# A change to a kernel

A Trainium2 kernel in Tile for eight cores. Each change is traced through the code before it is run; then its result is given, and at the end why.

## The inputs

From the reference program:

~~~python
kernel_name = 'mk_cond_seq_d2_seqx_r2_52c14e'
~~~

The reference program's inputs, by name, type and shape, before any split over the cores:

~~~text
x: bfloat16 [8, 512, 512]
cond_1024: bfloat16 [8, 512]
L0_cond_g1: bfloat16 [512]
L0_cond_w_ada1: bfloat16 [1024, 512]
L0_cond_b_ada1: bfloat16 [1024]
L0_cond_w_qkv: bfloat16 [1536, 512]
L0_cond_b_qkv: bfloat16 [1536]
L0_cond_w_proj: bfloat16 [512, 512]
L0_cond_b_proj: bfloat16 [512]
L0_cond_g2: bfloat16 [512]
L0_cond_w_ada2: bfloat16 [1024, 512]
L0_cond_b_ada2: bfloat16 [1024]
L0_cond_w_fc1: bfloat16 [2048, 512]
L0_cond_b_fc1: bfloat16 [2048]
L0_cond_w_fc2: bfloat16 [512, 2048]
L0_cond_b_fc2: bfloat16 [512]
L1_cond_norm1_w: bfloat16 [512]
L1_cond_film1_w: bfloat16 [512, 1024]
L1_cond_film1_b: bfloat16 [1024]
L1_cond_q_w: bfloat16 [512, 512]
L1_cond_q_b: bfloat16 [512]
L1_cond_k_w: bfloat16 [512, 512]
L1_cond_k_b: bfloat16 [512]
L1_cond_v_w: bfloat16 [512, 512]
L1_cond_v_b: bfloat16 [512]
L1_cond_proj_w: bfloat16 [512, 512]
L1_cond_proj_b: bfloat16 [512]
L1_cond_norm2_w: bfloat16 [512]
L1_cond_film2_w: bfloat16 [512, 1024]
L1_cond_film2_b: bfloat16 [1024]
L1_cond_mlp_w1: bfloat16 [512, 2048]
L1_cond_mlp_b1: bfloat16 [2048]
L1_cond_mlp_w2: bfloat16 [2048, 512]
L1_cond_mlp_b2: bfloat16 [512]
~~~

## The kernel

This version passes the check below. Parts that the changes do not touch are left out, as marked.

~~~python
from contextlib import ExitStack
from concourse import mybir
import concourse.bass as bass
from concourse.libnrt import PhysicalAddress, get_dma_mask_from_physical, logical_to_physical_core_id
from concourse.kernels.custom_comms.operand import DstId, remote_transfer
AF = mybir.ActivationFunctionType
ALU = mybir.AluOpType
AX = mybir.AxisListType
BF = mybir.dt.bfloat16
F16 = mybir.dt.float16
F32 = mybir.dt.float32
I16 = mybir.dt.int16
ALL8 = ("core_a", "core_b", "hbm")
AB = ("core_a", "core_b")
GROUPS = [list(range(8))]
def input_shard_spec():
    return {
        "x": (ALL8, None, None),
        "L0_cond_w_ada1": (ALL8, None),
        "L0_cond_b_ada1": (ALL8,),
        "L0_cond_w_ada2": (ALL8, None),
        "L0_cond_b_ada2": (ALL8,),
# ... lines 23 to 36 left out
def kernel(tc, ins, outs):
    nc = tc.nc
    out = outs[0]
    V, S, G, T = nc.vector, nc.scalar, nc.gpsimd, nc.tensor
    ET = mybir.EngineType
    L0 = lambda n: ins["L0_cond_" + n]
    L1 = lambda n: ins["L1_cond_" + n]
    with ExitStack() as es:
        es.enter_context(tc.manual_schedule())
# ... lines 46 to 50 left out
        gp = es.enter_context(tc.psum_pool(name="gp", bufs=2))
        att = ExitStack()
        ap_ = att.enter_context(tc.psum_pool(name="ap", bufs=2))
        op_ = att.enter_context(tc.psum_pool(name="op", bufs=1))
        res = es.enter_context(tc.sbuf_pool(name="res", bufs=10, reuse_waits="tile"))
# ... lines 56 to 58 left out
        def gps(dt=F32, n=512):
            return gp.tile([128, n], dt, name="g", tag="g")
        def load(eng, pool, shape, nm, ap):
            t = pool.tile(shape, BF, name=nm)
            eng.dma_start(out=t[:], in_=ap)
            return t
# ... lines 65 to 72 left out
        def brow(nm, ap):
            return load(nc.sync, cp, [128, 512], nm, ap.partition_broadcast(128))
        def after(dma, inst):
            tc.add_manual_dep(dma.ins, inst.ins.name,
                              mybir.DependencyInfo(mybir.DependencyClass.Sync, mybir.DependencyReason.DATA),
                              reason="keep bulk loads behind a small exchange")
        idb = cp.tile([128, 128], BF, name="idb")
        idf = cp.tile([128, 128], F32, name="idf")
        idh = cp.tile([128, 128], F16, name="idh")
        onf = cp.tile([128, 128], F32, name="onf")
        onbb = cp.tile([128, 128], BF, name="onbb")
# ... lines 84 to 91 left out
        cnt = cp.tile([1, 6], F32, name="cnt")
        for i, n in enumerate((1024 * 512, 1536 * 512, 1024 * 512, 512 * 512, 2048 * 512, 2048 * 512)):
            V.memset(cnt[:, i:i + 1], 1.0 / n)
        mhalf = cp.tile([128, 4], F32, name="mhalf")
        V.memset(mhalf[:], -0.5)
        m1536 = cp.tile([128, 1], F32, name="m1536")
        V.memset(m1536[:], -1536.0)
        p1536 = cp.tile([128, 1], F32, name="p1536")
        V.memset(p1536[:], 1536.0)
        selz = cp.tile([128, 4, 32], BF, name="selz")
# ... lines 102 to 104 left out
        bmask = cp.tile([128, 4, 16], BF, name="bmask")
# ... lines 106 to 109 left out
        def rstd_of(ss, n):
            ms = sp.tile([128, 4], F32, name="ms", tag="ms")
            G.tensor_scalar(out=ms[:, :n], in0=ss, scalar1=1e-6, scalar2=None, op0=ALU.add)
            rs = sp.tile([128, 4], F32, name="rstd", tag="rstd")
            G.tensor_tensor(out=rs[:, :n], in0=ms[:, :n], in1=mhalf[:, :n], op=ALU.pow)
            return rs
        def transpose4(src, dst, eng, pool=None):
            ps = (pool or gps)(BF)
            for k in range(4):
                T.transpose(ps[:, 128 * k:128 * k + 128], src[:, 128 * k:128 * k + 128], idb[:])
            v = ps[:].rearrange("p (k c) -> p k c", c=128)
            if eng is S:
                S.activation(dst, v, AF.Copy)
            else:
                V.tensor_copy(dst, v)
        x1a = cp.tile([1, 8, 2], F32, name="x1a")
        x1b = cp.tile([1, 8, 4], F32, name="x1b")
        e1r = st.tile([1, 8, 128], BF, name="e1r")
        e2r = cp.tile([1, 8, 640], BF, name="e2r")
        w1_ = wp.tile([128, 8192], BF, name="w1", tag="w1")
        qkvT = w1_[:, 0:6144].rearrange("p (r f) -> p r f", r=8)
        projT = w1_[:, 6144:8192].rearrange("p (r f) -> p r f", r=8)
        fc1T = wp.tile([128, 8, 1024], BF, name="fc1T", tag="w2")
        fc2T = wp.tile([128, 8, 1024], BF, name="fc2T", tag="w3")
        aw = wp.tile([128, 8, 520], BF, name="aw")
        xdT = rp.tile([128, 4, 512], BF, name="xdT", tag="b")
        turn = [0]
        def sps(dt=F32, n=512):
            turn[0] += 1
            pool, tag = ((ap_, "sc"), (op_, "po"), (ap_, "sc"), (op_, "pz"))[turn[0] % 4]
            return pool.tile([128, n], dt, name="sps", tag=tag)
        cstack = ExitStack()
# ... lines 142 to 146 left out
        with ss_:
            def share(dst, src, i, acq, **kw):
                kw = kw or dict(repeat="R p f -> S p R f")
                inc = cc.remote_dma_broadcast_einops(dst, src, remote_sem=cc.sems[i], **kw)
                cc.wait_inc(cc.sems[i], inc, acquire=[acq])
            junk = st.tile([128, 1024], BF, name="junk")
            acc = st.tile([128, 2], F32, name="acc")
            accb = st.tile([128, 4], F32, name="accb")
            def sums(a, c0, n, dst, i):
                ps = sps()
                T.matmul(ps[0:1, 0:n], onf[:, 0:1], a[:, 0:n], start=True, stop=True)
                x = st.tile([1, 4], F32, name="x1s%d" % i)
                r = V.tensor_tensor(out=x[:, 0:n], in0=ps[0:1, 0:n], in1=cnt[:, c0:c0 + n], op=ALU.mult)
                share(dst[:], x[:, 0:n], i, dst[:])
                return r
            V.tensor_reduce(out=acc[:, 0:1], in_=wa1[:], axis=AX.X, op=ALU.add, apply_absolute_value=True)
            S.activation(junk[:, 0:768], wqkv[:], AF.Abs, accum_out=acc[:, 1:2])
            cm = st.tile([8, 4], F32, name="cm")
# ... lines 165 to 168 left out
            xt = rp.tile([128, 4, 512], BF, name="xt")
# ... lines 170 to 178 left out
            wpj = s2.tile([128, 4, 256], BF, name="wpj")
# ... lines 180 to 182 left out
            stg = cp.tile([56, 128], BF, name="stg")
# ... lines 184 to 197 left out
            cqh = st.tile([8, 512], F16, name="cqh")
            cq = st.tile([8, 512], BF, name="cq")
            V.tensor_scalar(out=cqh[:], in0=cc_[:], scalar1=cm[:, 2:3], scalar2=1536.0, op0=ALU.mult, op1=ALU.add)
            V.tensor_scalar(out=cq[:], in0=cqh[:], scalar1=1536.0, scalar2=cm[:, 1:2], op0=ALU.subtract, op1=ALU.mult)
            cT = s2.tile([128, 2, 4, 8], BF, name="cT")
# ... lines 203 to 212 left out
            def scales(xr, n, nm):
                ps = sps()
                T.matmul(ps[:, 0:8 * n], onf[0:1, :], xr[:].rearrange("p r f -> p (r f)"), start=True, stop=True)
                isw = cp.tile([128, n], F32, name="isw" + nm)
                sw = cp.tile([128, n], F32, name="sw" + nm)
                V.tensor_reduce(out=isw[:], in_=ps[:, 0:8 * n].rearrange("p (r f) -> p f r", r=8), axis=AX.X,
                                op=ALU.add)
                V.tensor_scalar(out=isw[:], in0=isw[:], scalar1=1e-5, scalar2=None, op0=ALU.max)
                V.reciprocal(sw[:], isw[:])
                return isw, sw
            def tern(w, sc, n, nm, pool=st):
                y = pool.tile([128, n], F16, name="y" + nm)
                V.tensor_scalar(out=y[:], in0=w[:], scalar1=sc, scalar2=1536.0, op0=ALU.mult, op1=ALU.add)
                V.tensor_scalar(out=y[:], in0=y[:], scalar1=1537.0, scalar2=1535.0, op0=ALU.min, op1=ALU.max)
                return y
            def tpost(y, nb):
                ps = sps(F16, 1024)
                for j in range(nb):
                    T.transpose(ps[:, 128 * j:128 * j + 128], y[:, 128 * j:128 * j + 128], idh[:])
                return ps
            def tpevac(ps, nb, dst, eng):
                v = ps[:, 0:128 * nb].rearrange("p (j c) -> p j c", c=128)
                if eng is V:
                    V.tensor_scalar(out=dst, in0=v, scalar1=1536.0, scalar2=None, op0=ALU.subtract)
                else:
                    S.activation(dst, v, AF.Identity, bias=m1536[:, 0:1])
            ssx = st.tile([128, 4], F32, name="ssx")
            for t in range(4):
                S.activation(junk[:, 0:512], xt[:, t], AF.Square, scale=512 ** -0.5, accum_out=ssx[:, t:t + 1])
            rx = rstd_of(ssx[:], 4)
            xn = rp.tile([128, 4, 512], BF, name="xn", tag="a")
            for t in (3, 0, 1, 2):
                S.activation(xn[:, t], xt[:, t], AF.Copy, scale=rx[:, t:t + 1])
            iswa, swa = scales(x1a, 2, "a")
            a1T = st.tile([128, 4, 128], BF, name="a1T")
# ... lines 248 to 253 left out
            e1 = st.tile([8, 128], BF, name="e1")
# ... lines 255 to 257 left out
            qkvS = st.tile([128, 768], BF, name="qkvS")
# ... lines 259 to 265 left out
            def tpb(srcs, nm):
                ps = sps(BF, 1024)
                for j, s in enumerate(srcs):
                    T.transpose(ps[:, 128 * j:128 * j + 128], s, idb[:])
                r = s2.tile([128, 128 * len(srcs)], BF, name=nm)
                S.activation(r[:], ps[:, 0:128 * len(srcs)], AF.Copy)
                return r
            blk = lambda w, k: w[:, 128 * k:128 * k + 128]
            wqT = tpb([blk(wq, k) for k in range(4)], "wqT")
            wvT = tpb([blk(wv, k) for k in range(4)], "wvT")
            iswb, swb = scales(x1b, 4, "b")
            projS = st.tile([128, 256], BF, name="projS")
            ypr = tern(wpr, swb[:, 1:2], 256, "pr")
            ppr = tpost(ypr, 2)
            ya2 = tern(wa2, swb[:, 0:1], 512, "a2")
            def modrows(er, gb, nm, pool, eng):
                ps = pool()
                T.matmul(ps[:], onb[0:1, :], er[:, 0:4, 0:128], start=True, stop=True)
                a = cp.tile([128, 512], BF, name="modA" + nm)
# ... lines 285 to 287 left out
                b = cp.tile([128, 512], BF, name="modB" + nm)
                if eng is S:
                    S.activation(b[:], ps[:], AF.Copy)
                else:
                    V.tensor_copy(b[:], ps[:])
                return a, b
            yf1 = tern(wf1, swb[:, 2:3], 1024, "f1")
            A1, B1 = modrows(e1r, g1b, "1", gps, S)
            xm = [wk_.tile([128, 512], BF, name="xm", tag="xm", bufs=4) for _ in range(4)]
            mq = [sp.tile([128, 3, 2], F32, name="mq", tag="mq") for _ in range(2)]
            ym = [None] * 4
            def mul_a(t, E=V):
                E.tensor_tensor(out=xm[t][:], in0=xn[:, t], in1=A1[:], op=ALU.mult)
            def add_b(t, E=V):
                E.tensor_tensor(out=xm[t][:], in0=xm[t][:], in1=B1[:], op=ALU.add)
# ... lines 303 to 306 left out
            fc1S = rp.tile([128, 1024], BF, name="fc1S", tag="f0")
# ... lines 308 to 310 left out
            a2T = s2.tile([128, 4, 128], BF, name="a2T")
# ... lines 312 to 315 left out
            vec = cp.tile([128, 56], F32, name="vec")
            vqb = cp.tile([128, 8], BF, name="vqb")
            pe2 = ap_.tile([128, 1024], F32, name="pe2", tag="sc")
            paw = ap_.tile([128, 1024], F32, name="paw", tag="sc")
            def columns():
                V.tensor_copy(vec[:], pvec[:, 0:56])
                V.tensor_copy(vqb[:], pvec[:, 48:56])
                vrep = s2.tile([128, 4, 8], BF, name="vrep")
                V.tensor_copy(vrep[:], vqb[:, 4:8].unsqueeze(2).to_broadcast([128, 4, 8]))
                for t in range(2):
                    for k in range(4):
                        T.matmul(paw[:, 256 + t:257 + t], wkT[:, 256 * k + 128 * t:256 * k + 128 * t + 128], vqb[:, k:k + 1],
                                 start=(k == 0), stop=(k == 3))
                for k in range(4):
                    T.matmul(pe2[0:8, 512:768], vrep[:, k], wpj[:, k], start=(k == 0), stop=(k == 3))
# ... lines 331 to 338 left out
                T.matmul(paw[:, 0:256], blk(wqT, k), wkT[:, 256 * k:256 * k + 256], start=(k == 0), stop=(k == 3))
            def amax(t):
                V.tensor_reduce(out=mq[t // 2][:, 0, t % 2:t % 2 + 1], in_=xm[t][:], axis=AX.X, op=ALU.max,
                                apply_absolute_value=True)
            def step(p):
                V.tensor_scalar(out=mq[p][:, 1], in0=mq[p][:, 0], scalar1=1e-5, scalar2=1.0 / 127, op0=ALU.max,
                                op1=ALU.mult)
            def inv(p):
                V.reciprocal(mq[p][:, 2], mq[p][:, 1])
                for t in (2 * p, 2 * p + 1):
                    ym[t] = wk_.tile([128, 512], F16, name="qy", tag="qy", bufs=3)
                    S.activation(ym[t][:], xm[t][:], AF.Identity, scale=mq[p][:, 2, t % 2:t % 2 + 1], bias=p1536[:, 0:1])
            xqs = [None] * 4
            def finq(t):
                xq = xqs[t] = wk_.tile([128, 512], BF, name="xq", tag="xq", bufs=3)
                V.tensor_scalar(out=xq[:], in0=ym[t][:], scalar1=1536.0, scalar2=mq[t // 2][:, 1, t % 2:t % 2 + 1],
                                op0=ALU.subtract, op1=ALU.mult)
            def fint(t, eng):
                transpose4(xqs[t][:], xdT[:, :, 128 * t:128 * t + 128], eng)
            mul_a(0)
            mul_a(1)
            add_b(0)
            add_b(1)
            amax(0)
            amax(1)
            step(0)
            mul_a(2)
            inv(0)
            add_b(2)
            columns()
            amax(2)
            amax(3)
            step(1)
            inv(1)
            finq(0)
            finq(1)
            fint(0, V)
            finq(2)
            fint(1, V)
            finq(3)
            fint(2, S)
            fint(3, S)
            WQ = qkvT.rearrange("p (k h) c -> p k (h c)", h=2)
            WP = projT.rearrange("p (k h) c -> p k (h c)", h=2)
            qT = rp.tile([128, 4, 512], BF, name="qT", tag="c")
            kT = rp.tile([128, 4, 512], BF, name="kT", tag="d")
            vv = rp.tile([128, 4, 512], BF, name="vv", tag="e")
            isa = lambda i: iswa[:, i:i + 1]
            isb = lambda i: iswb[:, i:i + 1]
            def proj_q(g, hf):
                tk = slice(256 * hf, 256 * hf + 256)
                ps = gps(n=256)
                for k in range(4):
                    T.matmul(ps[:], WQ[:, k, 128 * g:128 * g + 128], xdT[:, k, tk], start=(k == 0), stop=(k == 3))
                V.tensor_scalar(out=qT[:, g, tk], in0=ps[:], scalar1=isa(1), scalar2=col("bqk", g), op0=ALU.mult,
                                op1=ALU.add)
            def proj_k(g):
                ps = gps()
                for k in range(4):
                    T.matmul(ps[:], WQ[:, k, 512 + 128 * g:640 + 128 * g], xdT[:, k], start=(k == 0), stop=(k == 3))
                    if k == 1:
                        yield
                V.tensor_scalar(out=kT[:, g], in0=ps[:], scalar1=isa(1), scalar2=col("bqk", 4 + g), op0=ALU.mult,
                                op1=ALU.add)
            def proj_v(t, ps):
                for k in range(4):
                    T.matmul(ps[:], xdT[:, k, 128 * t:128 * t + 128], WQ[:, k, 1024:1536], start=(k == 0),
                             stop=(k == 3))
            def evac_v(t, ps):
                V.scalar_tensor_tensor(out=vv[:, t], in0=ps[:], scalar=isa(1), in1=bvb[:], op0=ALU.mult, op1=ALU.add)
            col = lambda nm, i: vec[:, rows[nm] + i:rows[nm] + i + 1]
            vps = [op_.tile([128, 512], F32, name="vps", tag=tg) for tg in ("po", "pz")]
            e2 = s2.tile([8, 640], BF, name="e2")
            aws = s2.tile([128, 520], BF, name="aws")
            V.memset(aws[:, 258:264], 0.0)
            proj_q(0, 0)
            V.tensor_tensor(out=e2[:, 128:256], in0=pe2[0:8, 128:256], in1=bb["fb1"][:], op=ALU.add)
            V.tensor_tensor(out=e2[:, 256:384], in0=pe2[0:8, 256:384], in1=bb["fb2"][:], op=ALU.add)
            V.tensor_tensor(out=e2[:, 384:640], in0=pe2[0:8, 512:768], in1=pbh[:], op=ALU.add)
            V.scalar_tensor_tensor(out=e2[:, 0:128], in0=pe2[0:8, 0:128], scalar=iswb[0:8, 0:1], in1=bb["ba2"][:],
                                   op0=ALU.mult, op1=ALU.add)
            share(e2r[:], e2[:], 5, e2r[:], rearrange="R (S p) f -> S p R f")
            S.activation(aws[:, 0:258], paw[:, 0:258], AF.Copy)
            S.activation(aws[:, 264:520], paw[:, 512:768], AF.Copy)
            share(aw[:], aws[:], 7, aw[:])
            for _ in proj_k(0):
                pass
            proj_v(0, vps[0])
            evac_v(0, vps[0])
        def values2():
            proj_v(1, vps[1])
            evac_v(1, vps[1])
            for t in (2, 3):
                ps = gps()
                proj_v(t, ps)
                evac_v(t, ps)
                yield
        yf2 = s2.tile([128, 1024], F16, name="yf2")
        G.tensor_scalar(out=yf2[:], in0=wf2[:], scalar1=swb[:, 3:4], scalar2=1536.0, op0=ALU.mult, op1=ALU.add)
        G.tensor_scalar(out=yf2[:], in0=yf2[:], scalar1=1535.0, scalar2=1537.0, op0=ALU.max, op1=ALU.min)
        def share_fc2():
            fc2S = s2.tile([128, 2, 512], BF, name="fc2S")
            ps = gps(F16, 1024)
            for j in range(8):
                T.transpose(ps[:, 128 * j:128 * j + 128], yf2[:, 128 * j:128 * j + 128], idh[:])
            tpevac(ps, 8, fc2S[:].rearrange("p k (c j) -> p j k c", j=4), S)
            share(fc2T[:], fc2S[:].rearrange("p k f -> p (k f)"), 8, fc2T[:])
        e2b = cp.tile([128, 8, 128], BF, name="e2b")
        bvp = cp.tile([128, 512], BF, name="bvp")
        A2 = cp.tile([128, 512], BF, name="modA2")
        B2 = e2b[:, 4:8].rearrange("p r c -> p (r c)")
        ucol = cp.tile([128, 4], F32, name="ucol")
        fcol = [cp.tile([128, 8], F32, name="fcol%d" % i) for i in range(2)]
        e2d = nc.dram_tensor("e2d", [8, 640], BF, kind="Internal").ap()
        nc.sync.dma_start(out=e2d[:, :], in_=e2r[0:1].rearrange("o r c -> (o r) c"))
        nc.sync.dma_start(out=e2b[:], in_=e2d[:, 0:128].partition_broadcast(128))
        nc.sync.dma_start(out=bvp[:].rearrange("p (r c) -> p r c", r=2), in_=e2d[0:2, 384:640].partition_broadcast(128))
        def second_rows():
            ps = gps()
            for i in range(2):
                for r in range(8):
                    T.matmul(ps[:, 8 * i + r:8 * i + r + 1], e2r[:, r, 128 + 128 * i:256 + 128 * i], onb[0:1, 0:1],
                             start=True, stop=True)
            yield
            for i, nm in ((0, "n1"), (1, "n2")):
                f = fcol[i]
                V.scalar_tensor_tensor(out=f[:, 0:4], in0=ps[:, 8 * i:8 * i + 4], scalar=1.0,
                                       in1=vec[:, rows[nm]:rows[nm] + 4], op0=ALU.add, op1=ALU.mult)
                V.tensor_copy(f[:, 4:8], ps[:, 8 * i + 4:8 * i + 8])
            yield
            V.scalar_tensor_tensor(out=A2[:], in0=e2b[:, 0:4].rearrange("p r c -> p (r c)"), scalar=1.0, in1=g2b[:],
                                   op0=ALU.add, op1=ALU.mult)
            V.tensor_copy(ucol[:].rearrange("p (h t) -> p h t", h=2), aw[:, 0:2, 256:258])
        late = {}
        def keep_warm(n):
            ps = gps()
            for _ in range(n):
                T.matmul(ps[:], idb[:], bvb[:], start=True, stop=True)
        oT = [rp.tile([128, 4, 256], BF, name="oT%d" % i, tag="f%d" % i) for i in range(2)]
        zs = [cp.tile([128, 256], BF, name="zs%d" % i) for i in range(2)]
        odT = rp.tile([128, 4, 512], BF, name="odT", tag="a")
        x1, x2, x3 = [None] * 4, [None] * 4, [None] * 4
        xdT2 = rp.tile([128, 4, 512], BF, name="xdT2", tag="b")
        SC0 = 32 ** -0.5
        def sumsq(xs):
            n = len(xs)
            ss = sp.tile([128, 2], F32, name="ss", tag="ss")
            for i, x in enumerate(xs):
                j = wk_.tile([128, 512], BF, name="sqj", tag="qj")
                S.activation(j[:], x[:], AF.Square, scale=512 ** -0.5, accum_out=ss[:, i:i + 1])
            return rstd_of(ss[:, 0:n], n)
        def quant2(xs, dsts):
            m = sp.tile([128, 3, 2], F32, name="q2", tag="q2")
            for i, x in enumerate(xs):
                V.tensor_reduce(out=m[:, 0, i:i + 1], in_=x[:], axis=AX.X, op=ALU.max, apply_absolute_value=True)
            V.tensor_scalar(out=m[:, 1], in0=m[:, 0], scalar1=1e-5, scalar2=1.0 / 127, op0=ALU.max, op1=ALU.mult)
            V.reciprocal(m[:, 2], m[:, 1])
            ys = []
            for i, x in enumerate(xs):
                y = wk_.tile([128, 512], F16, name="qy", tag="qy", bufs=3)
                V.tensor_scalar(out=y[:], in0=x[:], scalar1=m[:, 2, i:i + 1], scalar2=1536.0, op0=ALU.mult, op1=ALU.add)
                ys.append(y)
            for i, y in enumerate(ys):
                V.tensor_scalar(out=dsts[i][:], in0=y[:], scalar1=1536.0, scalar2=m[:, 1, i:i + 1], op0=ALU.subtract,
                                op1=ALU.mult)
        def attn_pair(hf, pool, E=V):
            ts = (2 * hf, 2 * hf + 1)
            tt = lambda t: slice(128 * t, 128 * t + 128)
            def t4(x):
                ps = pool(BF)
                for k in range(4):
                    T.transpose(ps[:, 128 * k:128 * k + 128], x[:, 128 * k:128 * k + 128], idb[:])
                return ps
            def evac(dst, pss):
                for t, ps in zip(ts, pss):
                    v = ps[:].rearrange("p (k c) -> p k c", c=128)
                    if E is S:
                        S.activation(dst[:, :, tt(t)], v, AF.Copy)
                    else:
                        V.tensor_copy(dst[:, :, tt(t)], v)
            pzs, xb = [], []
            for i, t in enumerate(ts):
                tk = slice(128 * i, 128 * i + 128)
                pz = pool(BF, 1024)
                T.transpose(pz[:, 512:640], zs[hf][:, tk], idb[:])
                for g in range(4):
                    T.transpose(pz[:, 128 * g:128 * g + 128], oT[hf][:, g, tk], idb[:])
                pzs.append(pz)
                x = res.tile([128, 512], F32, name="res", tag="res")
                G.tensor_tensor(out=x[:], in0=xt[:, t], in1=bpb[:], op=ALU.add)
                xb.append(x)
            yield
            rz = sp.tile([128, 2, 4, 4], F32, name="rz", tag="rz")
            ot = []
            for i in range(2):
                zv = pzs[i][:, 512:640].rearrange("p (h r) -> p r h", h=4)
                V.reciprocal(rz[:, i, :, 0:2], zv[:, 0:4, 2:4])
                V.reciprocal(rz[:, i, :, 2:4], zv[:, 0:4, 0:2])
            for i in range(2):
                o = wk_.tile([128, 512], BF, name="ot", tag="ot")
                V.tensor_tensor(out=o[:].rearrange("p (a d) -> p a d", d=32),
                                in0=pzs[i][:, 0:512].rearrange("p (a d) -> p a d", d=32),
                                in1=rz[:, i].rearrange("p g h -> p (g h)").unsqueeze(2).to_broadcast([128, 16, 32]),
                                op=ALU.mult)
                ot.append(o)
            yield
            oq = [wk_.tile([128, 512], BF, name="oq", tag="oq") for _ in ts]
            quant2(ot, oq)
            yield
            pss = [t4(oq[0])]
            yield
            pss.append(t4(oq[1]))
            yield
            evac(odT, pss)
            yield
            pss = []
            for t in ts:
                ps = pool()
                for k in range(4):
                    T.matmul(ps[:], odT[:, k, tt(t)], WP[:, k], start=(k == 0), stop=(k == 3))
                pss.append(ps)
                yield
            for i, t in enumerate(ts):
                x1[t] = res.tile([128, 512], F32, name="res", tag="res")
                V.scalar_tensor_tensor(out=x1[t][:], in0=pss[i][:], scalar=isb(1), in1=xb[i][:], op0=ALU.mult, op1=ALU.add)
            rs = sumsq([x1[t] for t in ts])
            yield
            xm = [wk_.tile([128, 512], BF, name="xm", tag="xm", bufs=4) for _ in ts]
            for i, t in enumerate(ts):
                V.scalar_tensor_tensor(out=xm[i][:], in0=x1[t][:], scalar=rs[:, i:i + 1], in1=A2[:], op0=ALU.mult,
                                       op1=ALU.mult)
                G.tensor_tensor(out=x1[t][:], in0=x1[t][:], in1=bf2b[:], op=ALU.add)
            for i in range(2):
                V.tensor_tensor(out=xm[i][:], in0=xm[i][:], in1=B2, op=ALU.add)
            xq = [wk_.tile([128, 512], BF, name="xq", tag="xq", bufs=3) for _ in ts]
            quant2(xm, xq)
            yield
            pss = [t4(xq[0])]
            yield
            pss.append(t4(xq[1]))
            yield
            evac(xdT2, pss)
        pp = att.enter_context(tc.sbuf_pool(name="pp", bufs=4, reuse_waits="tile"))
        fb = att.enter_context(tc.sbuf_pool(name="fb", bufs=1, reuse_waits="tile"))
        units = [(hf, g, kp, pr) for hf in range(2) for g in range(4) for kp in range(2) for pr in range(2)]
        P = {}
        def scores(e):
            hf, g, kp, pr = units[e]
            sc = ap_.tile([128, 2, 2, 256], F32, name="sc", tag="sc")
            for kt in range(2):
                for j in range(2):
                    h = 32 * (2 * pr + j)
                    k0 = 128 * (2 * kp + kt)
                    T.matmul(sc[:, j, kt], kT[h:h + 32, g, k0:k0 + 128], qT[h:h + 32, g, 256 * hf:256 * hf + 256],
                             start=True, stop=True)
            P[e] = pp.tile([128, 2, 2, 256], BF, name="pt", tag="pt")
            S.activation(P[e][:], sc[:], AF.Exp, scale=SC0)
        pacc = {}
        def av(e):
            hf, g, kp, pr = units[e]
            if kp == 0 and pr == 0:
                pacc["o"] = op_.tile([128, 256], F32, name="po", tag="po")
                if g == 0:
                    pacc["z"] = op_.tile([128, 256], F32, name="pz", tag="pz")
            po, pz = pacc["o"], pacc["z"]
            for k2 in range(2):
                kt = 2 * kp + k2
                for j in range(2):
                    h = 2 * pr + j
                    T.matmul(po[32 * h:32 * h + 32, :], vv[:, kt, 128 * g + 32 * h:128 * g + 32 * h + 32], P[e][:, j, k2],
                             start=(kt == 0), stop=(kt == 3))
                for j in range(2):
                    z = 32 * ((2 * pr + j + 2) % 4)
                    T.matmul(pz[z:z + 32, :], selz[:, g], P[e][:, j, k2], start=(kt == 0 and g == 0),
                             stop=(kt == 3 and g == 3))
            if (kp, pr) == (1, 1):
                S.activation(oT[hf][:, g], po[:], AF.Copy)
                if g == 3:
                    V.tensor_copy(zs[hf][:], pz[:])
        nrm = cp.tile([16, 4], F32, name="nrm")
        def norms(src, n, i, c):
            ps = gp.tile([16, 512], F32, name="g", tag="g")
            for g in range(4):
                T.matmul(ps[:, 0:n], bmask[:, g], sqs[src, g][:, c], start=(g == 0), stop=(g == 3))
            V.tensor_reduce(out=nrm[:, i:i + 1], in_=ps[:, 0:n], axis=AX.X, op=ALU.max)
        sqs = {}
        def square(src, g, c):
            if (src, g) not in sqs:
                sqs[src, g] = pp.tile([128, 512], BF, name="sq", tag="sq", bufs=8)
            G.tensor_tensor(out=sqs[src, g][:, c], in0=(qT, kT)[src][:, g, c], in1=(qT, kT)[src][:, g, c], op=ALU.mult)
        def guard_flag(hf):
            c = slice(256 * hf, 256 * hf + 256)
            norms(0, 256, 0, c)
            yield
            if hf == 0:
                norms(1, 512, 1, slice(0, 512))
                yield
            V.tensor_tensor(out=nrm[:, 2:3], in0=nrm[:, 0:1], in1=nrm[:, 1:2], op=ALU.mult)
            ps = gp.tile([1, 16], F32, name="g", tag="g")
            T.transpose(ps[:], nrm[:, 2:3], idf[0:16, 0:16])
            V.tensor_reduce(out=nrm[0:1, 3:4], in_=ps[:], axis=AX.X, op=ALU.max)
            flag = cp.tile([1, 1], mybir.dt.int32, name="flag%d" % hf)
            V.tensor_scalar(out=flag[:], in0=nrm[0:1, 3:4], scalar1=64.0 * 64.0 * 32.0, scalar2=None, op0=ALU.is_gt)
            late["flag", hf] = flag
        def true_max(hf):
            fl = nc.values_load(late["flag", hf][:], min_val=0, max_val=1,
                                skip_runtime_bounds_check_because="is_gt gives 0 or 1")
            flat = lambda t: t[:].rearrange("p g c -> p (g c)")
            with tc.If(fl > 0, preferred_fallthrough_block=False):
                V.memset(zs[hf][:], 1.0)
                with tc.For_i(0, 4) as g, tc.For_i(0, 2) as t:
                    qg = fb.tile([128, 128], BF, name="qg", tag="qg")
                    V.tensor_copy(qg[:], flat(qT)[:, bass.ds(g * 512 + t * 128 + 256 * hf, 128)])
                    kg = fb.tile([128, 512], BF, name="kg", tag="kg")
                    V.tensor_copy(kg[:], flat(kT)[:, bass.ds(g * 512, 512)])
                    vg = fb.tile([128, 4, 128], BF, name="vg", tag="vg")
                    V.tensor_copy(vg[:], vv[:, :, bass.ds(g * 128, 128)])
                    og = fb.tile([128, 128], BF, name="og", tag="og")
                    for h in range(4):
                        hp = slice(32 * h, 32 * h + 32)
                        ps = gps()
                        T.matmul(ps[:], qg[hp, :], kg[hp, :], start=True, stop=True)
                        m = fb.tile([128, 4], F32, name="fm", tag="fm")
                        V.tensor_reduce(out=m[:, 0:1], in_=ps[:], axis=AX.X, op=ALU.max)
                        V.tensor_scalar(out=m[:, 1:2], in0=m[:, 0:1], scalar1=-SC0, scalar2=None, op0=ALU.mult)
                        p = fb.tile([128, 512], BF, name="fp", tag="fp")
                        S.activation(p[:], ps[:], AF.Exp, bias=m[:, 1:2], scale=SC0, accum_out=m[:, 2:3])
                        V.reciprocal(m[:, 3:4], m[:, 2:3])
                        V.tensor_scalar(out=p[:], in0=p[:], scalar1=m[:, 3:4], scalar2=None, op0=ALU.mult)
                        pT = fb.tile([128, 4, 128], BF, name="fpT", tag="fpT")
                        transpose4(p[:], pT[:], V)
                        po = gps(n=128)
                        for kt in range(4):
                            T.matmul(po[hp, :], vg[:, kt, 32 * h:32 * h + 32], pT[:, kt], start=(kt == 0),
                                     stop=(kt == 3))
                        V.tensor_copy(og[hp, :], po[hp, :])
                    V.tensor_copy(flat(oT[hf])[:, bass.ds(g * 256 + t * 128, 128)], og[:])
        def seq(*fs):
            for f in fs:
                r = f()
                if r is not None:
                    yield from r
                yield
        qa, qb = slice(0, 256), slice(256, 512)
        rows2 = second_rows()
        gA, gB = guard_flag(0), guard_flag(1)
        oA, oB = attn_pair(0, gps), attn_pair(1, lambda *a: gps6(*a))
        def kproj(g):
            for _ in proj_k(g):
                pass
            square(1, g, slice(0, 512))
        def qproj(g, hf):
            proj_q(g, hf)
            square(0, g, (qa, qb)[hf])
        vals = values2()
        go_ = lambda g: (lambda: next(g, None))
        plan = {
            0: [go_(vals)], 1: [lambda: kproj(1)], 2: [lambda: qproj(1, 0), go_(vals)], 4: [lambda: kproj(2)],
            5: [lambda: qproj(2, 0)], 6: [go_(rows2)], 7: [go_(rows2)], 8: [lambda: kproj(3)], 9: [lambda: qproj(3, 0)],
            10: [go_(rows2)], 11: [go_(gA)], 12: [go_(gA)], 13: [go_(gA)], 14: [lambda: qproj(0, 1)],
            15: [lambda: qproj(1, 1), share_fc2],
            16: [lambda: qproj(2, 1)], 17: [go_(oA)], 18: [go_(oA), go_(oA), lambda: qproj(3, 1)],
            22: [go_(oA), go_(oA)], 23: [go_(oA), go_(gB)], 24: [go_(oA), go_(gB)], 25: [go_(oA), go_(oA)], 27: [go_(oA)],
            28: [lambda: keep_warm(2)], 29: [lambda: keep_warm(2)], 30: [lambda: keep_warm(2)],
        }
        n = len(units)
        scores(0)
        square(0, 0, qa)
        square(1, 0, slice(0, 512))
        for e in range(n):
            if e + 1 < n:
                scores(e + 1)
            for f in plan.get(e, ()):
                f()
            if e > 0:
                av(e - 1)
            if e == 16:
                for _ in rows2:
                    pass
                cstack.close()
                true_max(0)
        av(n - 1)
        for f in (gB, oA):
            for _ in f:
                pass
        keep_warm(3)
        true_max(1)
        att.close()
        g6 = es.enter_context(tc.psum_pool(name="g6", bufs=6, reuse_waits="tile"))
        hp_ = es.enter_context(tc.sbuf_pool(name="hp", bufs=1, reuse_waits="tile"))
        def gps6(dt=F32, n=512):
            return g6.tile([128, n], dt, name="g6", tag="g6")
        F1 = fc1T[:].rearrange("p (k h) c -> p k (h c)", h=2)
        F2 = fc2T[:].rearrange("p r (k c) -> p (r k) c", k=2)
        hT = [None, None]
        hm = [None, None]
        trs = [None, None]
        def fc(hf, W, src, bias, scale, absmax):
            tk = slice(256 * hf, 256 * hf + 256)
            hT[hf] = hp_.tile([128, 16, 256], BF, name="hT", tag="hT%d" % hf)
            if absmax:
                trs[hf] = hp_.tile([128, 4, 256], BF, name="tr", tag="tr", bufs=2)
            for j in range(16):
                ps = gps6(n=256)
                for k in range(4):
                    T.matmul(ps[:], W[:, k, 128 * j:128 * j + 128], src[:, k, tk], start=(k == 0), stop=(k == 3))
                if scale is None:
                    S.activation(hT[hf][:, j], ps[:], AF.Gelu, bias=col(bias, j))
                else:
                    S.activation(hT[hf][:, j], ps[:], AF.Gelu, bias=col(bias, j), scale=scale)
                yield
        def habs(hf, c):
            ab = trs[hf]
            if c > 0:
                ab = hp_.tile([128, 4, 256], BF, name="ab", tag="ab", bufs=2)
            V.tensor_scalar(out=ab[:].bitcast(I16), in0=hT[hf][:, 4 * c:4 * c + 4].bitcast(I16), scalar1=0x7FFF,
                            scalar2=None, op0=ALU.bitwise_and)
            if c > 0:
                V.tensor_tensor(out=trs[hf][:], in0=trs[hf][:], in1=ab[:], op=ALU.max)
        def hquant(hf):
            tr = trs[hf]
            for n in (2, 1):
                V.tensor_tensor(out=tr[:, 0:n], in0=tr[:, 0:n], in1=tr[:, n:2 * n], op=ALU.max)
            yield
            ps = gps(BF, 256)
            for i in range(2):
                T.transpose(ps[:, 128 * i:128 * i + 128], tr[:, 0, 128 * i:128 * i + 128], idb[:])
            yield
            m = hm[hf] = sp.tile([128, 8], F32, name="hm", tag="hm")
            V.tensor_reduce(out=m[:, 0:2], in_=ps[:].rearrange("p (i c) -> p i c", c=128), axis=AX.X, op=ALU.max)
            V.tensor_scalar(out=m[:, 2:4], in0=m[:, 0:2], scalar1=1e-5, scalar2=1.0 / 127, op0=ALU.max, op1=ALU.mult)
            V.reciprocal(m[:, 4:6], m[:, 2:4])
            sq = sp.tile([128, 2], BF, name="hs", tag="hs")
            V.tensor_copy(sq[:], m[:, 4:6])
            dg = [wk_.tile([128, 128], BF, name="dg", tag="dg") for _ in range(2)]
            for i in range(2):
                V.tensor_scalar(out=dg[i][:], in0=idb[:], scalar1=sq[:, i:i + 1], scalar2=None, op0=ALU.mult)
            yield
            ps = gps(n=256)
            for i in range(2):
                T.matmul(ps[:, 128 * i:128 * i + 128], onbb[:], dg[i][:], start=True, stop=True)
            yield
            sb = wk_.tile([128, 256], BF, name="sb", tag="sb")
            V.tensor_copy(sb[:], ps[:])
            V.reciprocal(m[:, 2:4], sq[:])
            V.tensor_scalar(out=m[:, 6:8], in0=m[:, 2:4], scalar1=isb(3), scalar2=None, op0=ALU.mult)
            yield
            for c in range(4):
                hy = hp_.tile([128, 4, 256], F16, name="hy", tag="hy", bufs=2)
                hc = hT[hf][:, 4 * c:4 * c + 4]
                V.tensor_tensor(out=hy[:], in0=hc, in1=sb[:].unsqueeze(1).to_broadcast([128, 4, 256]), op=ALU.mult)
                V.tensor_scalar(out=hc, in0=hy[:], scalar1=12582912.0, scalar2=12582912.0, op0=ALU.add, op1=ALU.subtract)
                yield
        def fc2(t):
            hf, i = t // 2, t % 2
            ps = gps6()
            for j in range(16):
                T.matmul(ps[:], hT[hf][:, j, 128 * i:128 * i + 128], F2[:, j], start=(j == 0), stop=(j == 15))
                if j % 4 == 3:
                    yield
            x2[t] = res.tile([128, 512], F32, name="res", tag="res")
            V.scalar_tensor_tensor(out=x2[t][:], in0=ps[:], scalar=hm[hf][:, 6 + i:7 + i], in1=x1[t][:], op0=ALU.mult,
                                   op1=ALU.add)
        hT1 = rp.tile([128, 4, 512], BF, name="hT1", tag="c")
        hT2 = rp.tile([128, 4, 512], BF, name="hT2", tag="b")
        def filmed(x, t, dst, f):
            rs = sumsq([x])
            yield
            xn_ = wk_.tile([128, 512], BF, name="xnf", tag="xn1")
            V.tensor_scalar(out=xn_[:], in0=x[:], scalar1=rs[:, 0:1], scalar2=None, op0=ALU.mult)
            yield
            ps = gps(BF)
            for k in range(4):
                T.transpose(ps[:, 128 * k:128 * k + 128], xn_[:, 128 * k:128 * k + 128], idb[:])
            for k in range(4):
                V.tensor_scalar(out=dst[:, k, 128 * t:128 * t + 128], in0=ps[:, 128 * k:128 * k + 128],
                                scalar1=f[:, k:k + 1], scalar2=f[:, 4 + k:5 + k], op0=ALU.mult, op1=ALU.add)
        TT = rp.tile([128, 4, 512], BF, name="TT", tag="d")
        vp = rp.tile([128, 4, 512], BF, name="vp", tag="e")
        def l1_tt(hf):
            tk = slice(256 * hf, 256 * hf + 256)
            for g in range(4):
                ps = gps6(n=256)
                for k in range(4):
                    T.matmul(ps[:], aw[:, 2 * k + g // 2, 128 * (g % 2):128 * (g % 2) + 128], hT1[:, k, tk],
                             start=(k == 0), stop=(k == 3))
                S.activation(TT[:, g, tk], ps[:], AF.Identity, bias=ucol[:, g:g + 1])
        def l1_vp(t):
            ps = gps6()
            for k in range(4):
                T.matmul(ps[:], hT1[:, k, 128 * t:128 * t + 128], aw[:, 2 * k:2 * k + 2, 264:520], start=(k == 0),
                         stop=(k == 3))
            S.activation(vp[:, t], ps[:], AF.Copy)
            G.tensor_tensor(out=x2[t][:], in0=x2[t][:], in1=bvp[:], op=ALU.add)
        def l1_attn(t):
            ps = gps6()
            for g in range(4):
                T.matmul(ps[:], TT[:, g, 128 * t:128 * t + 128], hT1[:, g], start=(g == 0), stop=(g == 3))
            sc = 512 ** -0.5
            m = sp.tile([128, 4], F32, name="am", tag="am")
            V.tensor_reduce(out=m[:, 0:1], in_=ps[:], axis=AX.X, op=ALU.max)
            V.tensor_scalar(out=m[:, 1:2], in0=m[:, 0:1], scalar1=-sc, scalar2=None, op0=ALU.mult)
            p = wk_.tile([128, 512], BF, name="p1", tag="p1")
            S.activation(p[:], ps[:], AF.Exp, bias=m[:, 1:2], scale=sc, accum_out=m[:, 2:3])
            yield
            V.reciprocal(m[:, 3:4], m[:, 2:3])
            pT = wk_.tile([128, 4, 128], BF, name="pT", tag="pT")
            transpose4(p[:], pT[:], V)
            yield
            po = gps6()
            for kt in range(4):
                T.matmul(po[:], pT[:, kt], vp[:, kt], start=(kt == 0), stop=(kt == 3))
            x3[t] = res.tile([128, 512], F32, name="res", tag="res")
            V.scalar_tensor_tensor(out=x3[t][:], in0=po[:], scalar=m[:, 3:4], in1=x2[t][:], op0=ALU.mult, op1=ALU.add)
        def mlp1_out(t):
            hf, i = t // 2, t % 2
            ov = out.rearrange("b (p t) f -> p b t f", t=4)
            for c in ((slice(0, 512),) if t < 2 else (slice(0, 256), slice(256, 512))):
# ... lines 857 to 862 left out
                ot = hp_.tile([128, n], BF, name="fo", tag="fo%d%d" % (t, c.start))
                V.tensor_tensor(out=ot[:], in0=ps[:], in1=x3[t][:, c], op=ALU.add)
                pieces.append((ot[:], gas[t][c.start // 256], ov[:, :, t, c]))
        m1 = wp.tile([128, 4, 2048], BF, name="m1", tag="w1")
        m2 = wp.tile([128, 16, 512], BF, name="m2", tag="w2")
        slots = lambda v: v.rearrange("p (r f) -> p r f", r=8)
        wide = aw[:].rearrange("p r f -> p (r f)")
        gas = [[fc2T[:, :, 0:512]], [fc2T[:, :, 512:1024]],
# ... lines 871 to 873 left out
        def go(main, *others):
            i = 0
            for _ in main:
                for g, at in others:
                    for a in at:
                        if a == i:
                            next(g, None)
                i += 1
            for g, at in others:
                for a in at:
                    if a >= i:
                        next(g, None)
        for _ in range(3):
            next(oB)
        def each(f, *args):
            for a in args:
                f(*a)
                yield
        bA, bB = each(habs, *[(0, c) for c in range(4)]), each(habs, *[(1, c) for c in range(4)])
        go(fc(0, F1, xdT2, "bf1", isb(2), True), (bA, (4,)), (oB, (6, 7, 7, 8, 9, 9)), (bA, (9,)), (oB, (11,)))
        keep_warm(14)
        for f in (oB, bA):
            for _ in f:
# ... lines 897 to 914 left out
        for _ in hB:
# ... lines 916 to 923 left out
        for _ in fm[0], fm[1]:
# ... lines 925 to 927 left out
        for _ in fm[2]:
# ... lines 929 to 931 left out
        for _ in fm[3]:
            pass
        at = [l1_attn(t) for t in range(4)]
# ... lines 935 to 960 left out
        def bias2(t):
            G.tensor_tensor(out=x3[t][:], in0=x3[t][:], in1=mb2b[:], op=ALU.add)
# ... lines 963 to 965 left out
        for p in range(2):
# ... lines 967 to 969 left out
            for t in (2 * p, 2 * p + 1):
                for _ in mlp1_out(t):
                    pass
        with tc.collective(replica_groups=GROUPS, shared_outs=[fc2T[:], aw[:], TT[:], vp[:]], sems=len(pieces)) as oc:
            for arm in tc.SwitchCoreId([ET.Pool, ET.SP], n=512):
                rank = arm.logical % 8
# ... lines 976 to 989 left out
~~~

## The check

Each version is built for the chip and then run in the instruction-level simulator with its race detector on. The run must end, and the outputs must be finite and agree with the reference within bounds. A version can fail by a data race, a semaphore race, a deadlock, NaN or inf, wrong values, a read of memory that it has not written, or a refusal by the build. The simulator fills memory that was never written with NaN and refuses most reads of bytes that still belong to an earlier tile. Tile gives a tile its slot at its first write; tiles of one tag take their slots in the order in which the code first writes them, while other ready work may be reordered; a deadlock over slots is found when the kernel is built.

## Change 1, to the kernel above

~~~diff
--- before.py
+++ after.py
@@ -425,14 +425,10 @@
                 pass
             proj_v(0, vps[0])
             evac_v(0, vps[0])
-        def values2():
-            proj_v(1, vps[1])
-            evac_v(1, vps[1])
-            for t in (2, 3):
-                ps = gps()
-                proj_v(t, ps)
-                evac_v(t, ps)
-                yield
+        def values2(t):
+            ps = vps[1] if t == 1 else gps()
+            proj_v(t, ps)
+            evac_v(t, ps)
         yf2 = s2.tile([128, 1024], F16, name="yf2")
         G.tensor_scalar(out=yf2[:], in0=wf2[:], scalar1=swb[:, 3:4], scalar2=1536.0, op0=ALU.mult, op1=ALU.add)
         G.tensor_scalar(out=yf2[:], in0=yf2[:], scalar1=1535.0, scalar2=1537.0, op0=ALU.max, op1=ALU.min)
@@ -582,17 +578,18 @@
         fb = att.enter_context(tc.sbuf_pool(name="fb", bufs=1, reuse_waits="tile"))
         units = [(hf, g, kp, pr) for hf in range(2) for g in range(4) for kp in range(2) for pr in range(2)]
         P = {}
-        def scores(e):
-            hf, g, kp, pr = units[e]
-            sc = ap_.tile([128, 2, 2, 256], F32, name="sc", tag="sc")
+        def scores(i):
+            hf, g, kp, _ = units[2 * i]
+            sc = [ap_.tile([128, 2, 2, 256], F32, name="sc", tag="sc") for _ in range(2)]
             for kt in range(2):
-                for j in range(2):
-                    h = 32 * (2 * pr + j)
-                    k0 = 128 * (2 * kp + kt)
-                    T.matmul(sc[:, j, kt], kT[h:h + 32, g, k0:k0 + 128], qT[h:h + 32, g, 256 * hf:256 * hf + 256],
+                k0 = 128 * (2 * kp + kt)
+                for h in range(4):
+                    hp = slice(32 * h, 32 * h + 32)
+                    T.matmul(sc[h // 2][:, h % 2, kt], kT[hp, g, k0:k0 + 128], qT[hp, g, 256 * hf:256 * hf + 256],
                              start=True, stop=True)
-            P[e] = pp.tile([128, 2, 2, 256], BF, name="pt", tag="pt")
-            S.activation(P[e][:], sc[:], AF.Exp, scale=SC0)
+            for pr in range(2):
+                p = P[2 * i + pr] = pp.tile([128, 2, 2, 256], BF, name="pt", tag="pt")
+                S.activation(p[:], sc[pr][:], AF.Exp, scale=SC0)
         pacc = {}
         def av(e):
             hf, g, kp, pr = units[e]
@@ -690,34 +687,30 @@
         def qproj(g, hf):
             proj_q(g, hf)
             square(0, g, (qa, qb)[hf])
-        vals = values2()
         go_ = lambda g: (lambda: next(g, None))
         plan = {
-            0: [go_(vals)], 1: [lambda: kproj(1)], 2: [lambda: qproj(1, 0), go_(vals)], 4: [lambda: kproj(2)],
-            5: [lambda: qproj(2, 0)], 6: [go_(rows2)], 7: [go_(rows2)], 8: [lambda: kproj(3)], 9: [lambda: qproj(3, 0)],
-            10: [go_(rows2)], 11: [go_(gA)], 12: [go_(gA)], 13: [go_(gA)], 14: [lambda: qproj(0, 1)],
-            15: [lambda: qproj(1, 1), share_fc2],
-            16: [lambda: qproj(2, 1)], 17: [go_(oA)], 18: [go_(oA), go_(oA), lambda: qproj(3, 1)],
-            22: [go_(oA), go_(oA)], 23: [go_(oA), go_(gB)], 24: [go_(oA), go_(gB)], 25: [go_(oA), go_(oA)], 27: [go_(oA)],
-            28: [lambda: keep_warm(2)], 29: [lambda: keep_warm(2)], 30: [lambda: keep_warm(2)],
+            0: [lambda: values2(1), lambda: kproj(1), lambda: qproj(1, 0)], 1: [lambda: values2(2), lambda: values2(3)],
+            2: [lambda: kproj(2), lambda: qproj(2, 0)], 3: [go_(rows2), go_(rows2)],
+            4: [lambda: kproj(3), lambda: qproj(3, 0)], 5: [go_(rows2), lambda: qproj(0, 1)], 6: [go_(gA), go_(gA), go_(gA), share_fc2],
+            7: [lambda: qproj(1, 1)], 8: [go_(oA), lambda: qproj(2, 1)], 9: [go_(oA), go_(oA), lambda: qproj(3, 1)],
+            11: [go_(oA), go_(oA), go_(oA)], 12: [go_(oA), go_(oA), go_(gB), go_(gB)], 13: [go_(oA)], 14: [go_(oA)],
         }
-        n = len(units)
+        n = len(units) // 2
         scores(0)
         square(0, 0, qa)
         square(1, 0, slice(0, 512))
-        for e in range(n):
-            if e + 1 < n:
-                scores(e + 1)
-            for f in plan.get(e, ()):
+        for i in range(n):
+            if i + 1 < n:
+                scores(i + 1)
+            for f in plan.get(i, ()):
                 f()
-            if e > 0:
-                av(e - 1)
-            if e == 16:
+            av(2 * i)
+            av(2 * i + 1)
+            if i == 7:
                 for _ in rows2:
                     pass
                 cstack.close()
                 true_max(0)
-        av(n - 1)
         for f in (gB, oA):
             for _ in f:
                 pass
~~~

### Trace

1. The diff, in order.
 - `values2` goes from a generator to `values2(t)`; it uses `vps[1]` (tag "pz") or `gps()` (tag "g"), and writes `vv[:, t]`.
 - `scores(i)` now handles two units: two "sc" tiles and two "pt" tiles, with four row groups per `kt`.
 - `plan` is rewritten from 31 trips to 15; this reorders users of the "g" slots.
 - The main loop runs 16 trips, with `av(2 * i)` and `av(2 * i + 1)` after the plan. `true_max(0)` moves to `i == 7`, the trailing `av(n - 1)` goes, and the three `keep_warm(2)` entries go.

2. `values2`. Do the V values exist before `av` reads them? Trip 0 runs `values2(1)`, then `av(0)` and `av(1)`, which have kp=0 and read kt 0 and 1; kt 0 was written by `evac_v(0, vps[0])`. Trip 1 runs `values2(2)` and `values2(3)` before `av(2)` and `av(3)`, which read kt 2 and 3. `vps[1]` is evacuated before `av(0)` first writes `pacc["z"]` under tag "pz". Closed by the plan preceding both `av` calls.

3. `scores`, PSUM. One `sc` tile is 2*2*256*4 = 4096 bytes, two banks. `sc[h // 2][:, h % 2, kt]` gives heads 0 to 3 four different banks: A0, A1, B0, B1. The Trainium skill's PSUM page warns that matmuls from different row tiles must not write one bank at once. Here each bank sees one row tile only (h=0 always A0, and so on), and kt=1 goes to the second half of the same bank. Each matmul has `start=True` on disjoint columns and accumulates nothing, so clearing bits harms nothing. Head h of pair `pr` sits in tile `pr` at j = h % 2, the layout that `av` reads. The row ranges of `kT` and `qT` match.

4. Slots "sc" (bufs=2) and "pt" (bufs=4). `scores(1)` in trip 0 needs both "sc" slots, freed by the two Exp instructions of `scores(0)`, which are earlier on ScalarE. P[0..3] fill the four "pt" slots. `scores(2)` in trip 1 needs P[0] and P[1] back; their readers `av(0)` and `av(1)` are issued in trip 0. The middle trip 7 is alike: `scores(8)` takes the slots of P[12] and P[13], read in trip 6. Trip 15 issues no scores. No cycle here.

5. Projections before scores. The index is i = 8*hf + 2*g + kp. `scores(2)` (g=1) is called in trip 1, its producers in plan 0. `scores(4)` in trip 3, producers in plan 2. `scores(6)` in trip 5, producers in plan 4. `scores(8)` in trip 7, `qproj(0,1)` in plan 5. `scores(10)` in trip 9, plan 7. `scores(12)` in trip 11, plan 8. `scores(14)` in trip 13, plan 9. Every producer precedes.

6. Flags and `true_max`. `gA` has two yields, so three nexts in plan 6 finish it and set `late["flag", 0]`; all of its squares are written by plan 4. `rows2` gets three nexts (plan 3 twice, plan 5) and finishes before `oA` reads `A2`. `true_max(0)` at i == 7 follows `av(15)`, which writes `oT[0]` and `zs[0]`; `oA` starts in plan 8. `share_fc2` in plan 6 precedes `cstack.close()`. The last trip's `av(31)` replaces the removed call, and the flag for hf 1 is set by the `gB` nexts of plan 12.

7. Tag "g" in plan 8. The pool is `psum_pool(name="gp", bufs=2)`. The first next on `oA` runs up to the first yield: for two tokens it writes `pz = pool(BF, 1024)`, so `pzs[0]` and `pzs[1]` occupy both "g" slots. Their last readers are `V.reciprocal(rz[:, i, :, 0:2], zv...)` and the `V.tensor_tensor` that makes `o`; both lie after that yield, so they are emitted in plan 9. Between them plan 8 runs `qproj(2, 1)`, where `ps = gps(n=256)` asks for a third "g" tile.

8. Does something free a slot in time? The matmuls into `ps` wait for the release of `pzs[0]`, hence for VectorE's multiply of plan 9. `proj_q` ends with `V.tensor_scalar(out=qT[:, g, tk], in0=ps[:]...)`, emitted on VectorE before that multiply. The Trainium skill's PSUM page states that the VectorE queue is strict FIFO. In code order the chain is: TensorE's `ps` waits for the plan 9 multiply; the multiply stands behind the `tensor_scalar`; the `tensor_scalar` waits for `ps`. That is a closed cycle.

9. Could Tile lift the plan 9 reads ahead? Ready work may be reordered in general, and the reads depend only on the transposes, so a free scheduler could break the cycle. The kernel enters `tc.manual_schedule()`, whose name says that the issue order is the code's. The old plan fits that: `qproj(2, 1)` stood at trip 16, the first `oA` next at 17, and at 18 two more `oA` nexts came before `qproj(3, 1)`, so no "g" user stood between the fill and the drain. The passing `inv(1)`, whose fourth "qy" tile needs the later `finq(0)`, is no counterexample: its write is on ScalarE and the freeing read on VectorE, and nothing ahead of that read on VectorE waits for the fourth tile, so no queue cycle forms.

10. A second place, plan 12. The nexts on `oA` run as 1 (plan 8), 2 and 3 (plan 9), 4 to 6 (plan 11), 7 and 8 (plan 12). Nexts 7 and 8 each write one projection `ps`, filling both "g" slots; their reader, the `V.scalar_tensor_tensor` into `x1[t]`, belongs to next 9 in plan 13. Plan 12 then runs `gB`, whose `norms` takes `gp.tile([16, 512]...)` and reads it with `V.tensor_reduce`, ahead of that reader on VectorE. The same cycle forms. In the old plan `gB` ran at 23 and 24 with at most one `oA` tile held, and next 8 came at 25 together with 9.

11. Plan 11 is clean: nexts 4, 5 and 6 fill and evacuate with nothing between. After plan 14 (next 10) no "g" tile is held, so the drain is clean.

12. Weighing. Data order, banks, and the "sc", "pt", "po" and "pz" slots close. Two spots put a third "g" tile between the filling of a two-slot pool and the VectorE instructions that would free it, with a VectorE reader of the third tile queued first. Plan 8 is met first and depends on no data. The forecast is a deadlock over slots, found at the build; the remaining doubt is whether the scheduler may move the freeing reads forward.

Verdict before the run: it deadlocks (chance of passing: 14 in 100).

### Result

The version deadlocked.

~~~text
concourse.bass_interp.DeadlockException: Deadlock detected!
Tile g_1145 (needed by I-1146, InstMatmult from kernel.py::392) is waiting for a slot of tag 'g' (without tag= or offset=, a tile's tag is its name) of pool 'gp' (bufs=2); all of that tag's slots are held by g_1129, g_1137.
If the tiles on a line above must be live at the same time, raise bufs= for their tag or give some of them another tag.
Core 0, ins I-1147, InstMatmult from kernel.py::392 deadlocked waiting for instruction I-1146, InstMatmult from kernel.py::392 to start in instruction I-1147
Core 0, ins I-1148, InstMatmult from kernel.py::392 deadlocked waiting for instruction I-1147, InstMatmult from kernel.py::392 to start in instruction I-1148
Core 0, ins I-1150, InstTensorScalarPtr from kernel.py::393 deadlocked waiting for instruction I-1149, InstMatmult from kernel.py::392 to complete in instruction I-1150
Core 0, ins I-1151, InstTensorTensor from kernel.py::625 deadlocked waiting for instruction I-1150, InstTensorScalarPtr from kernel.py::393 to complete in instruction I-1151
Core 0, ins I-1154, InstMatmult from kernel.py::605 deadlocked waiting for instruction I-1149, InstMatmult from kernel.py::392 to start in instruction I-1154
Core 0, ins I-1155, InstMatmult from kernel.py::605 deadlocked waiting for instruction I-1154, InstMatmult from kernel.py::605 to start in instruction I-1155
Core 0, ins I-1156, InstMatmult from kernel.py::609 deadlocked waiting for instruction I-1155, InstMatmult from kernel.py::605 to start in instruction I-1156
Core 0, ins I-1157, InstMatmult from kernel.py::609 deadlocked waiting for instruction I-1156, InstMatmult from kernel.py::609 to start in instruction I-1157
Core 0, ins I-1158, InstMatmult from kernel.py::605 deadlocked waiting for instruction I-1157, InstMa
~~~

## Trying a fix

Steps 7 and 8 found this: `g_1129` and `g_1137` are the two `pz` tiles, `g_1145` is the `ps` of `qproj(2, 1)`, and I-1150 is its evacuation. Step 10 names the same slip in plan 12. Each two-slot holding can be moved behind the third user; the message is cut.

~~~diff
--- before.py
+++ after.py
@@ -693,6 +693,6 @@
             2: [lambda: kproj(2), lambda: qproj(2, 0)], 3: [go_(rows2), go_(rows2)],
             4: [lambda: kproj(3), lambda: qproj(3, 0)], 5: [go_(rows2), lambda: qproj(0, 1)], 6: [go_(gA), go_(gA), go_(gA), share_fc2],
-            7: [lambda: qproj(1, 1)], 8: [go_(oA), lambda: qproj(2, 1)], 9: [go_(oA), go_(oA), lambda: qproj(3, 1)],
-            11: [go_(oA), go_(oA), go_(oA)], 12: [go_(oA), go_(oA), go_(gB), go_(gB)], 13: [go_(oA)], 14: [go_(oA)],
+            7: [lambda: qproj(1, 1)], 8: [lambda: qproj(2, 1), go_(oA)], 9: [go_(oA), go_(oA), lambda: qproj(3, 1)],
+            11: [go_(oA), go_(oA), go_(oA)], 12: [go_(gB), go_(gB), go_(oA), go_(oA)], 13: [go_(oA)], 14: [go_(oA)],
         }
         n = len(units) // 2
~~~

Both tiles that `oA` holds over a trip boundary are now filled last in their plan, and the next plan starts with their readers, so every "g" slot is freed by an instruction issued earlier. `qproj(2, 1)` still precedes `scores(12)`, and `gB` still follows `qproj(3, 1)`. The "sc", "pt", "po" and "pz" slots are released in code order too. The remaining risk is a fault behind the deadlock, in the unprinted lines or the earlier `cstack.close()`. Chance of passing: 88 in 100.

The patched version passed the check.

The run confirms that the two moves together remove the deadlock and leave outputs within bounds; the patched version was not run on a chip. The patch cures the fault and keeps the paired heads and the shorter plan. It gives up the place of `qproj(2, 1)` behind the first `oA` step, and that of both `gB` steps behind two projections. The move of the `gB` steps was not tested alone, so its need is not proven.

## Why change 1 failed

The rule: where the issue order is the code's, a tile that needs a slot must come after the last readers of the tile that holds it, unless those readers can run on another queue without waiting for the new tile. Here they stand behind its own reader on VectorE, whose queue is strict FIFO by the Trainium skill's PSUM page. Before the change, `qproj(2, 1)` ran in trip 16, ahead of the first `oA` step.

On a chip. The build stops while the instructions are being ordered, so no program exists and nothing reaches a chip.

The trace in hindsight. The forecast was right. Steps 7 and 8 decided it, and the message bears them out on the slots and on the waiting projection. Its printed part ends before the multiply of plan 9, so that link of the cycle is read from the code.

Step 9 rested on a guess from the name `tc.manual_schedule()`; the result settles that the freeing reads were not moved forward. Step 10's second spot recounts correctly from the code, but no run showed it by itself: the patched version runs both `gB` steps before the `oA` steps that fill the slots in plan 12.

To carry over. When generator steps are regrouped over a two-slot PSUM tag, count the tiles held at each yield and check that no other user of the tag that would exceed its slots comes before the step that reads them, unless those reads can run without waiting for that user. They cannot where its own reader queues ahead of them on the same engine.
